# A change to a kernel

A Trainium2 kernel in raw Bass. Each change is traced through the code before it is run; then its result is given, and at the end why.

## The inputs

From the reference program:

~~~python
kernel_name = 'mk_decoder_preln_d4_seqx_r8_3357f6'
~~~

The reference program's inputs, by name, type and shape:

~~~text
x: float32 [8, 128, 128]
ctx_1024: float32 [8, 128, 128]
mask_BxSxS2_bf0: bool [8, 128, 128]
L0_attn_Wq: float32 [128, 1024]
L0_attn_Wkv: float32 [128, 64]
L0_attn_null_kv: float32 [64]
L0_attn_Wout: float32 [1024, 128]
L0_xattn_Wk: float32 [128, 128]
L0_xattn_bk: float32 [128]
L0_xattn_Wq: float32 [128, 128]
L0_xattn_bq: float32 [128]
L0_xattn_Wv: float32 [128, 128]
L0_xattn_bv: float32 [128]
L0_xattn_W1: float32 [128, 512]
L0_xattn_b1: float32 [512]
L0_xattn_W2: float32 [512, 128]
L0_xattn_b2: float32 [128]
L0_ffn_w_gate: float32 [512, 128]
L0_ffn_w_up: float32 [512, 128]
L0_ffn_w_down: float32 [128, 512]
L1_attn_in_proj_w: float32 [644, 128]
L1_attn_conv_w: float32 [384, 4]
L1_attn_conv_b: float32 [384]
L1_attn_init_states: float32 [4, 64, 64]
L1_attn_dt_bias: float32 [4]
L1_attn_A_log: float32 [4]
L1_attn_D: float32 [4]
L1_attn_norm_w: float32 [256]
L1_attn_out_proj_w: float32 [128, 256]
L1_xattn_wq_w: float32 [128, 128]
L1_xattn_wq_b: float32 [128]
L1_xattn_wk_w: float32 [128, 128]
L1_xattn_wk_b: float32 [128]
L1_xattn_wv_w: float32 [128, 128]
L1_xattn_wv_b: float32 [128]
L1_xattn_wo_w: float32 [128, 128]
L1_xattn_wo_b: float32 [128]
L1_ffn_router_scale: float32 [128]
L1_ffn_router_w: float32 [128, 8]
L1_ffn_gating_w: float32 [8, 2, 256, 128]
L1_ffn_linear_w: float32 [8, 256, 128]
L1_ffn_per_expert_scale: float32 [8]
L2_attn_Wq: float32 [128, 768]
L2_attn_Wk: float32 [128, 768]
L2_attn_Wv: float32 [128, 1536]
L2_attn_Wg: float32 [128, 1536]
L2_attn_Wo: float32 [1536, 128]
L2_attn_conv_q: float32 [768, 4]
L2_attn_conv_k: float32 [768, 4]
L2_attn_conv_v: float32 [1536, 4]
L2_attn_Wgk: float32 [128, 12]
L2_attn_Wb: float32 [128, 12]
L2_attn_b_b: float32 [12]
L2_attn_A_log: float32 [12]
L2_attn_dt_bias: float32 [12]
L2_attn_g_norm_weight: float32 [128]
L2_xattn_w_q: float32 [128, 128]
L2_xattn_b_q: float32 [128]
L2_xattn_w_k: float32 [128, 128]
L2_xattn_b_k: float32 [128]
L2_xattn_w_v: float32 [128, 128]
L2_xattn_b_v: float32 [128]
L2_xattn_w_o: float32 [128, 128]
L2_xattn_b_o: float32 [128]
L2_ffn_router_w: float32 [64, 128]
L2_ffn_correction_bias: float32 [64]
L2_ffn_up_w: float32 [64, 128, 64]
L2_ffn_down_w: float32 [64, 64, 128]
L2_ffn_shared_up_w: float32 [128, 256]
L2_ffn_shared_down_w: float32 [256, 128]
L3_attn_w_r: float32 [128, 128]
L3_attn_w_k: float32 [128, 128]
L3_attn_w_v: float32 [128, 128]
L3_attn_w_g: float32 [128, 128]
L3_attn_w_o: float32 [128, 128]
L3_attn_time_maa_k: float32 [128]
L3_attn_time_maa_v: float32 [128]
L3_attn_time_maa_r: float32 [128]
L3_attn_time_maa_g: float32 [128]
L3_attn_time_decay: float32 [16]
L3_attn_time_faaaa: float32 [16]
L3_attn_ln_g: float32 [128]
L3_attn_ln_b: float32 [128]
L3_xattn_Wq: float32 [128, 128]
L3_xattn_Wk: float32 [128, 128]
L3_xattn_Wv: float32 [128, 128]
L3_xattn_Wo: float32 [128, 128]
L3_ffn_W1: float32 [8, 128, 512]
L3_ffn_b1: float32 [8, 512]
L3_ffn_W2: float32 [8, 512, 128]
L3_ffn_b2: float32 [8, 128]
L3_ffn_Wr: float32 [128, 8]
L3_ffn_br: float32 [8]
~~~

## The kernel

This version passes the check below. Parts that the changes do not touch are left out, as marked.

~~~python
import numpy as np
import concourse.bass as bass
from concourse import mybir
F32 = mybir.dt.float32
BF16 = mybir.dt.bfloat16
U8 = mybir.dt.uint8
ALU = mybir.AluOpType
ACT = mybir.ActivationFunctionType
X = mybir.AxisListType.X
B, T, D = 8, 128, 128
H, HD = 16, 8
TOK = B * T
# ... lines 13 to 62 left out
def layer_norm(nc, g, st, loads, awaited):
    norm = Norm(nc, g, st, name="first_")
    with nc.Block() as block:
# ... lines 66 to 69 left out
        def _(dve):
            for half in range(2):
                norm.take_moments(dve, half)
# ... lines 73 to 83 left out
        def _(act):
            for half in range(2):
                norm.keep(act, half, g.bank[half])
# ... lines 87 to 114 left out
class Norm:
# ... lines 116 to 129 left out
    def take_moments(self, dve, half, eps=1e-5):
        nc, g = self.nc, self.g
        if half < self.rooted:
            return
        for n in range(4 * half, 4 * half + 4):
            nc.vector.bn_stats(self.stats[:, n, :], g.x[:, n, :])
        dve.drain()
        for n in range(4 * half, 4 * half + 4):
            nc.vector.bn_aggr(self.moments[:, n, :], self.stats[:, n, :])
        dve.drain()
        b = slice(4 * half, 4 * half + 4)
        nc.vector.tensor_scalar(self.var[:, b], self.moments[:, b, 1], eps, None, ALU.add).then_inc(self.var_ready, 1)
# ... lines 142 to 167 left out
    def keep(self, act, half, bank):
        if half < self.kept:
            return
        self.await_turned(act, half)
        self.nc.scalar.activation(self.g.hT[:, half * HALF:(half + 1) * HALF], bank[:], ACT.Copy).then_inc(self.hT_kept, 1)
# ... lines 173 to 175 left out
def multi_query_attention(nc, g, w, st):
# ... lines 177 to 180 left out
    norm, ahead = Norm(nc, g, st), Norm(nc, g, st, ahead=True)
# ... lines 182 to 190 left out
    bank = g.bank
# ... lines 192 to 212 left out
        j, half = (Q0.index(i), 0) if i in Q0 else (Q1.index(i), 1)
# ... lines 214 to 219 left out
    with nc.Block() as block:
# ... lines 221 to 243 left out
        def _(pe):
# ... lines 245 to 248 left out
            def make_queries(i):
                j, half = (Q0.index(i), 0) if i in Q0 else (Q1.index(i), 1)
                make(i, w["wq"][:, j * 128:(j + 1) * 128], half)
            def make_values(i, half):
                await_kept(pe, i - 4)
                for j in range(4):
                    b = 4 * half + j
                    last = nc.tensor.matmul(part(i)[:, j * DH:(j + 1) * DH], g.hT[:, b * T:(b + 1) * T],
                                            w["wkv2"][:, 0:DH], start=True, stop=True)
                last.then_inc(made, 1)
# ... lines 259 to 323 left out
            make_queries(Q0[0])
            norm.turn(pe, 1, part(3))
            make_queries(Q0[1])
            make_queries(Q0[2])
            make_queries(Q0[3])
            make_values(VAL0, 0)
            scores(0)
            make_queries(Q0[4])
            make_queries(Q0[5])
            make_queries(Q0[6])
            scores(1)
            make_queries(Q0[7])
            make(KV1, w["wkv2"], 1)
            for i in Q1:
                make_queries(i)
            make_values(VAL1, 1)
# ... lines 340 to 367 left out
        def _(act):
# ... lines 369 to 403 left out
            for s in range(2, UNITS + 2):
# ... lines 405 to 408 left out
                if s == 32:
                    ahead.keep(act, 0, bank[4])
# ... lines 411 to 414 left out
        def _(dve):
# ... lines 416 to 421 left out
            def keep_values(i, half):
                dve.wait_ge(made, MADE.index(i) + 1)
                nc.vector.tensor_tensor(kv[:, 4 * half:4 * half + 4, :], rows_of(part(i)[:, 0:4 * DH], 4),
                                        bc(w["null_row"][:, 0:DH], 1, 4), ALU.subtract).then_inc(kept_dve, 1)
# ... lines 426 to 440 left out
                if m >= 4:
                    dve.wait_ge(projected, (m - 4) // 2 + 1)
                nc.vector.tensor_copy(oT[:, m % 4, :], oT_bank).then_inc(oT_kept, 1)
            def add(h):
                dve.wait_ge(projected, h + 1)
                nc.vector.tensor_tensor(g.x[:, h // 2, :], g.x[:, h // 2, :], out_bank(h), ALU.add).then_inc(added, 1)
            dve.wait_ge(g.x_loaded, 16)
            norm.take_moments(dve, 0)
            norm.take_moments(dve, 1)
            norm.scale(dve, 0)
            norm.scale(dve, 1)
            keep_keys(KV0, 0)
            dve.wait_ge(null_done, 1)
            dve.drain()
            nc.vector.tensor_tensor(g.x[:], g.x[:], bc(bank[0][:, 0:D], 1, B), ALU.add).then_inc(null_done, 1)
            keep_queries(Q0[1])
            keep_queries(Q0[3])
            keep_values(VAL0, 0)
            find_shift(0)
            keep_queries(Q0[5])
            keep_queries(Q0[7])
            find_shift(1)
            invert(0)
            keep_keys(KV1, 1)
            keep_queries(Q1[1])
            keep_queries(Q1[3])
            invert(1)
            keep_queries(Q1[5])
            keep_queries(Q1[7])
            keep_values(VAL1, 1)
            for s in range(2, UNITS + 6):
                if s % 2 == 1 and 0 <= s - 7:
                    add((s - 7) // 2)
                if s % 2 == 0 and 0 <= s - 3 < UNITS:
                    keep_turned(s - 3)
                if s < UNITS:
                    find_shift(s)
                if 2 <= s - 1 < UNITS:
                    invert(s - 1)
                if 0 <= s - 4 < UNITS:
                    keep_mixed(s - 4)
                if s == 24:
                    dve.drain()
                    ahead.take_moments(dve, 0)
                if s == 29:
                    dve.wait_ge(norm.turned, 2)
                    ahead.scale(dve, 0)
    g.norm_scaled, g.norm_kept = 1, 1
def small_head_attention(nc, g, w, st, scale, keys_from, shared_mask=None, per_sequence=False, out_weight=None):
    LAST = B + 4
    G = 4
    split = Norm.is_kept(g)
    FIRST = HALF // 2 if split else HALF
    carries = out_weight is not None
    norm = Norm(nc, g, st)
    ahead = Norm(nc, g, st, ahead=True) if carries else None
    ks, values = st.sb("ks", [128, 4, TOK]), st.sb("values", [T, B, H, 4 * HD])
    shift, kT, minus = st.sb("shift", [128, 4]), st.sb("kT", [128, HALF]), st.sb("minus", [128, T])
    slots = values[:].rearrange("p b (j s) (t d) -> p (b j) (s t) d", s=2, d=HD)[:, :, 0::5, :]
    counters = values[:].rearrange("p b (j s) d -> p (b j) (s d)", s=2)[:, :, 2 * HD::4 * HD + 1]
    qT, oT = st.sb("qT", [128, TOK]), st.sb("oT", [128, TOK])
    top, q_first, q_top = st.sb("top", [T, 128]), st.sb("q_first", [128, TOK]), st.sb("q_top", [128, T])
    pT, raw = st.sb("pT", [T, 2, H, T]), st.sb("raw", [128, 2, T])
    inv, o = st.sb("inv", [T, H // 2, 2]), st.sb("o", [T, H // 2, 2, HD])
    (cleared, shift_ready, minus_ready, places_ready, mask_ready, copies_ready, mask_made, mask_kept, q_made, q_kept, q_first_kept, k_made, k_made_too, k_kept, k_kept_by_dve, k_kept_too,
     kT_kept, v_made, v_kept, biased, scored, topped, top_turned, q_topped, flipped, exped, mixed, raw_kept, turned,
     normed, o_turned, oT_kept, projected, added) = (
        st.sem(s) for s in ("cleared", "shift_ready", "minus_ready", "places_ready", "mask_ready", "copies_ready", "mask_made", "mask_kept", "q_made",
                            "q_kept", "q_first_kept", "k_made", "k_made_too", "k_kept", "k_kept_by_dve", "k_kept_too", "kT_kept", "v_made", "v_kept", "biased", "scored",
                            "topped", "top_turned", "q_topped", "flipped", "exped", "mixed", "raw_kept", "turned",
                            "normed", "o_turned", "oT_kept", "projected", "added"))
    bank = g.bank
    score, flip = bank[0:4], bank[4:8]
    k_bank_too = bank[3]
    masked = per_sequence or shared_mask is not None
    if per_sequence:
        places = st.sb("places", [128, 4, T], BF16)
    elif masked:
        copies = st.sb("copies", [T, 4, 4, 32], BF16)
        mask_turned, by_query, by_key = st.sb("mask_turned", [T, T], BF16), st.sb("by_query", [128, 4, T], BF16), st.sb("by_key", [128, 4, T], BF16)
# ... lines 521 to 527 stand in the diff
        return t[:, half * HALF:(half + 1) * HALF]
    with nc.Block() as block:
        @block.sync
        def _(sp):
            start_loads(sp, st.loads, [])
        @block.gpsimd
        def _(pool):
            def scale_mask(n):
                nc.gpsimd.tensor_scalar(g.mask_parts[:, n, :, :], g.mask8[:, n, :, :], NEG, None, ALU.mult).then_inc(mask_ready, 1)
            if per_sequence:
                nc.gpsimd.memset(places[:], 0.0)
                pool.drain()
                for m in range(4):
                    last = nc.gpsimd.tensor_copy(places[:, m, 32 * m:32 * m + 32], g.corner_bf[:])
                last.then_inc(places_ready, 1)
            pool.wait_ge(w.loaded, 16)
            nc.gpsimd.tensor_tensor(shift[:], g.in_group[:], w["bk"].to_broadcast([128, 4]), ALU.mult)
            pool.drain()
            nc.gpsimd.tensor_tensor(shift[:, 0:3], shift[:, 0:3], g.top_row[:, 0:3], ALU.subtract).then_inc(shift_ready, 1)
            norm.invert(pool, 0)
            nc.gpsimd.memset(top[:], 0.0)
            nc.gpsimd.tensor_scalar(minus[:], g.top_row[:, 3:4].to_broadcast([128, T]), -1.0, None, ALU.mult).then_inc(minus_ready, 1)
            norm.invert(pool, 1)
            if per_sequence:
                pool.wait_ge(g.mask_loaded, 64)
                scale_mask(0)
                scale_mask(1)
            for b in range(4):
                nc.gpsimd.memset(values[:, b, :, :], 0.0)
            pool.drain()
            nc.gpsimd.memset(counters[:, 0:32, :], 1.0).then_inc(cleared, 1)
            for b in range(4, B):
                nc.gpsimd.memset(values[:, b, :, :], 0.0)
            pool.drain()
            nc.gpsimd.memset(counters[:, 32:64, :], 1.0).then_inc(cleared, 1)
            if per_sequence:
                for n in range(2, 5):
                    scale_mask(n)
            pool.wait_ge(kT_kept, 1)
            for r in range(4):
                nc.gpsimd.tensor_scalar(ks[:, r, HALF:TOK], kT[:], g.in_group[:, r:r + 1], shift[:, r:r + 1],
                                        ALU.mult, ALU.add).then_inc(k_kept_too, 1)
            if last_bias:
                pool.wait_ge(norm.h_ready, 4 * (2 - norm.scaled))
                nc.gpsimd.tensor_tensor(g.x[:], g.x[:], bc(w["bo"], 1, B), ALU.add).then_inc(biased, 1)
            if per_sequence:
                for n in range(5, B):
                    scale_mask(n)
            if carries:
                ahead.invert(pool, 0)
        @block.tensor
        def _(pe):
            def make_first_keys():
                nc.tensor.matmul(k_bank[0][:, 0:FIRST], w["wk"], keys_from[:, 0:FIRST], start=True, stop=True).then_inc(k_made, 1)
                if split:
                    nc.tensor.matmul(k_bank_too[:, 0:HALF - FIRST], w["wk"], keys_from[:, FIRST:HALF],
                                     start=True, stop=True).then_inc(k_made_too, 1)
            def make_more_keys():
                nc.tensor.matmul(k_bank[1][:], w["wk"], half_of(keys_from, 1), start=True, stop=True).then_inc(k_made, 1)
            def make_values(half):
                nc.tensor.matmul(v_bank[half][:], g.ident, bc(w["bv"], 1, 4), start=True, stop=False, skip_group_check=True)
                for j in range(4):
                    b = 4 * half + j
                    last = nc.tensor.matmul(v_bank[half][:, j * D:(j + 1) * D], g.ctxT[:, b * T:(b + 1) * T], w["wv"],
                                            start=False, stop=True, skip_group_check=True)
# ... lines 593 to 600 stand in the diff
                pe.wait_ge(copies_ready, 1)
                for m in range(4):
                    last = nc.tensor.matmul(mask_banks[1][:, m * T:(m + 1) * T], copies[:, m, :, :].rearrange("p i q -> p (i q)"),
                                            shared_mask, start=True, stop=True)
                last.then_inc(mask_made, 1)
            def repeat_turned_mask():
                pe.wait_ge(mask_kept, 1)
                for m in range(4):
                    last = nc.tensor.matmul(mask_banks[2][:, m * T:(m + 1) * T], copies[:, m, :, :].rearrange("p i q -> p (i q)"),
                                            mask_turned[:], start=True, stop=True)
                last.then_inc(mask_made, 1)
            def scores(n):
                if n == 0:
                    pe.wait_ge(q_kept, 1)
                    pe.wait_ge(q_first_kept, 1)
                    pe.wait_ge(k_kept, 4)
# ... lines 617 to 622 stand in the diff
                if n >= 3:
                    pe.wait_ge(raw_kept, n - 2)
                if n >= 4:
                    pe.wait_ge(oT_kept, n - 3)
                if per_sequence:
                    if n == 0:
                        pe.wait_ge(places_ready, 1)
                    pe.wait_ge(mask_ready, n + 1)
                    for m in range(4):
                        for i in range(G):
                            rows = slice(32 * i, 32 * i + 32)
                            nc.tensor.matmul(score[i][:], places[rows, m, :], bc(g.mask_parts[rows, n, m, :], 1, 4),
                                             start=(m == 0), stop=False, skip_group_check=True)
                elif masked:
                    if n == 0:
                        pe.wait_ge(mask_kept, 3)
                    for m in range(4):
                        for i in range(G):
                            rows = slice(32 * i, 32 * i + 32)
                            nc.tensor.matmul(rows_of(score[i][:], 4)[:, :, 32 * m:32 * m + 32], by_key[rows, m, :],
                                             bc(g.corner_bf[rows, :], 1, 4), start=(m == 0), stop=False, skip_group_check=True)
                for i in range(G):
                    rows = slice(32 * i, 32 * i + 32)
                    nc.tensor.matmul(score[i][:, 0:3 * T], q_first[rows, n * T:(n + 1) * T], ks[rows, 0:3, n * T:(n + 1) * T],
                                     start=not masked, stop=False, skip_group_check=True)
                for i in range(G):
                    rows = slice(32 * i, 32 * i + 32)
                    nc.tensor.matmul(score[i][:, 3 * T:4 * T], qT[rows, n * T:(n + 1) * T], ks[rows, 3, n * T:(n + 1) * T],
                                     start=False, stop=True, skip_group_check=True).then_inc(scored, 1)
            def flip_scores(n):
                pe.wait_ge(q_topped, n + 1)
                if n == 0:
# ... lines 655 to 661 stand in the diff
                if n >= 2:
                    pe.wait_ge(normed, n - 1)
                if n >= 4 and out_weight is not None:
                    pe.wait_ge(added, n - 3)
                if masked:
                    for m in range(4):
                        for i in range(G):
                            rows = slice(32 * i, 32 * i + 32)
                            part = g.mask_parts[rows, n, m, :] if per_sequence else by_query[rows, m, :]
                            nc.tensor.matmul(rows_of(flip[i][:], 4)[:, :, 32 * m:32 * m + 32], part,
                                             bc(g.corner_bf[rows, :], 1, 4), start=(m == 0), stop=False, skip_group_check=True)
                for r in range(4):
                    for i in range(G):
                        rows = slice(32 * i, 32 * i + 32)
                        nc.tensor.matmul(flip[i][:, r * T:(r + 1) * T], ks[rows, r, n * T:(n + 1) * T],
                                         q_top[rows, :] if r < 3 else qT[rows, n * T:(n + 1) * T],
                                         start=(not masked and r == 0), stop=False, skip_group_check=True)
                for i in range(G):
                    rows = slice(32 * i, 32 * i + 32)
                    nc.tensor.matmul(flip[i][:, 3 * T:4 * T], minus[rows, :], q_top[rows, :],
                                     start=False, stop=True, skip_group_check=True).then_inc(flipped, 1)
            def mix_values(n):
                pe.wait_ge(exped, G * (n + 1))
                if n + 2 < B:
                    pe.wait_ge(topped, G * (n + 2) + 1)
                for R in range(2):
                    for s in range(2):
                        for j in range(4):
                            h = 8 * R + 2 * j + s
                            last = nc.tensor.matmul(mix[32 * j:32 * j + 32, R * T:(R + 1) * T], values[:, n, h, :],
                                                    pT[:, n % 2, h, :], start=(s == 0), stop=(s == 1))
                last.then_inc(mixed, 1)
            def turn_out(n):
                pe.wait_ge(normed, n + 1)
                if n + 3 < B:
                    pe.wait_ge(topped, G * (n + 3) + 2)
                if n >= 1:
                    pe.wait_ge(oT_kept, n)
                nc.tensor.transpose(o_bank, o[:].rearrange("p m s d -> p (m s d)"), g.ident).then_inc(o_turned, 1)
            def turn_top(n):
                pe.wait_ge(topped, G * (n + 1))
                nc.tensor.transpose(top_bank, top[:], g.ident).then_inc(top_turned, 1)
            def project(n):
                pe.wait_ge(oT_kept, n + 1)
                if n + 3 < B:
                    pe.wait_ge(exped, G * (n + 3) + 2)
                if n >= 1:
                    pe.wait_ge(added, n)
                nc.tensor.matmul(out_bank, oT[:, n * T:(n + 1) * T], out_weight, start=True, stop=True).then_inc(projected, 1)
            def turn_mixed(n):
                pe.wait_ge(raw_kept, n + 1)
                if n + 1 < B:
                    pe.wait_ge(exped, G * (n + 1) + 1)
                if n >= 1:
                    pe.wait_ge(normed, n)
                for R in range(2):
                    last = nc.tensor.transpose(turned_bank[:, R * T:(R + 1) * T], raw[:, R, :], g.ident)
                last.then_inc(turned, 1)
            pe.wait_ge(w.loaded, 16)
            if shared_mask is not None:
                turn_shared_mask()
            if norm.kept:
                make_queries(0)
                make_first_keys()
            elif keys_here:
                norm.turn(pe, 0, hT_bank[0])
                make_queries(0)
                make_first_keys()
            else:
                make_first_keys()
            if shared_mask is not None:
                repeat_turned_mask()
            make_values(0)
            if not keys_here:
# ... lines 736 to 751 stand in the diff
                if 0 <= k - 1 < B:
                    flip_scores(k - 1)
                if 0 <= k - 2 < B:
                    mix_values(k - 2)
                if k < B:
                    turn_top(k)
                if 0 <= k - 3 < B:
                    turn_out(k - 3)
                if 0 <= k - 4 < B and out_weight is not None:
                    project(k - 4)
                if carries and k == B + 1:
                    ahead.turn(pe, 0, score[2])
                if 0 <= k - 2 < B:
                    turn_mixed(k - 2)
        @block.scalar
        def _(act):
            def keep_keys():
                act.wait_ge(shift_ready, 1)
                act.wait_ge(k_made, 1)
                for r in range(4):
                    nc.scalar.activation(ks[:, r, 0:FIRST], k_bank[0][:, 0:FIRST], ACT.Identity, bias=shift[:, r:r + 1],
                                         scale=g.in_group[:, r:r + 1]).then_inc(k_kept, 1)
            def keep_more_keys():
                act.wait_ge(k_made, 2)
                nc.scalar.activation(kT[:], k_bank[1][:], ACT.Copy).then_inc(kT_kept, 1)
            def keep_queries(half):
                act.wait_ge(q_made, half + 1)
                nc.scalar.activation(half_of(qT, half), q_bank[half][:], ACT.Identity, bias=w["bq"]).then_inc(q_kept, 1)
            def keep_values(half):
                act.wait_ge(cleared, half + 1)
                act.wait_ge(v_made, half + 1)
                nc.scalar.activation(slots[:, 32 * half:32 * half + 32], v_bank[half][:].rearrange("p (m s d) -> p m s d", s=2, d=HD),
                                     ACT.Copy).then_inc(v_kept, 1)
            def weigh(n, banks):
                if n >= 2:
                    act.wait_ge(mixed, n - 1)
                for i in banks:
                    act.wait_ge(flipped, G * n + i + 1)
                    nc.scalar.activation(pT[:, n % 2, 4 * i:4 * i + 4, :], rows_of(flip[i][:], 4), ACT.Exp,
                                         scale=scale).then_inc(exped, 1)
            def keep_out(n):
                act.wait_ge(o_turned, n + 1)
                nc.scalar.activation(oT[:, n * T:(n + 1) * T], o_bank, ACT.Copy).then_inc(oT_kept, 1)
            def keep_raw(n):
                act.wait_ge(mixed, n + 1)
                nc.scalar.activation(raw[:], rows_of(mix[:, 0:2 * T], 2), ACT.Copy).then_inc(raw_kept, 1)
            if norm.kept:
                keep_queries(0)
            elif keys_here:
                norm.keep(act, 0, hT_bank[0])
                keep_queries(0)
            keep_keys()
# ... lines 804 to 814 stand in the diff
            for k in range(1, LAST):
                if 0 <= k - 1 < B:
                    weigh(k - 1, (0, 1))
                if 0 <= k - 2 < B:
                    keep_raw(k - 2)
                if 0 <= k - 3 < B:
                    keep_out(k - 3)
                if 0 <= k - 1 < B:
                    weigh(k - 1, (2, 3))
                if carries and k == B + 2:
                    ahead.keep(act, 0, score[2])
        @block.vector
        def _(dve):
            def keep_shared_mask():
                nc.vector.tensor_copy(copies[:], bc(g.ident_bf[:].rearrange("p (m q) -> p m q", m=4), 2, 4)).then_inc(copies_ready, 1)
                for m, (out, cols) in enumerate(((mask_turned[:], T), (by_query[:].rearrange("p m k -> p (m k)"), HALF),
                                                 (by_key[:].rearrange("p m k -> p (m k)"), HALF))):
                    dve.wait_ge(mask_made, m + 1)
                    nc.vector.tensor_copy(out, mask_banks[m][:, 0:cols]).then_inc(mask_kept, 1)
            def keep_keys():
                dve.wait_ge(shift_ready, 1)
                dve.wait_ge(k_made_too, 1)
                for r in range(4):
                    nc.vector.tensor_scalar(ks[:, r, FIRST:HALF], k_bank_too[:, 0:HALF - FIRST], g.in_group[:, r:r + 1], shift[:, r:r + 1],
                                            ALU.mult, ALU.add).then_inc(k_kept_by_dve, 1)
            def find_top(n):
                if n >= 1:
                    dve.wait_ge(top_turned, n)
                for i in range(G):
                    dve.wait_ge(scored, G * n + i + 1)
                    nc.vector.tensor_reduce(top[:, 32 * i + 24:32 * i + 28], rows_of(score[i][:], 4), X,
                                            ALU.max).then_inc(topped, 1)
            def keep_top(n):
                dve.wait_ge(top_turned, n + 1)
                dve.wait_ge(q_first_kept, n // 4 + 1)
                nc.vector.tensor_tensor(q_top[:], q_first[:, n * T:(n + 1) * T], top_bank, ALU.add).then_inc(q_topped, 1)
            def keep_first_queries(half):
                dve.wait_ge(q_kept, half + 1)
                nc.vector.tensor_scalar(half_of(q_first, half), half_of(qT, half), g.not_last[:], None,
                                        ALU.mult).then_inc(q_first_kept, 1)
            def normalise(n):
                dve.wait_ge(turned, n + 1)
                heads = rows_of(turned_bank[:, 0:2 * T], H // 2)
                nc.vector.reciprocal(inv[:], heads[:, :, 2 * HD:2 * HD + 2])
                dve.drain()
                nc.vector.tensor_tensor(o[:], heads[:, :, 0:2 * HD].rearrange("p m (s d) -> p m s d", s=2),
                                        bc(inv[:], 3, HD), ALU.mult).then_inc(normed, 1)
            def add(n):
                if n == 0 and last_bias:
                    dve.wait_ge(biased, 1)
                dve.wait_ge(projected, n + 1)
# ... lines 866 to 878 stand in the diff
                    dve.drain()
                    ahead.take_moments(dve, 0)
                if carries and k == 9:
                    norm.await_turned(dve, 1)
                    ahead.scale(dve, 0)
# ... lines 884 to 890 stand in the diff
                if 0 <= k - 2 < B:
                    normalise(k - 2)
    if carries:
        g.norm_scaled, g.norm_kept = 1, 1
    return oT, ks
def cross_attention(nc, g, w, st):
    small_head_attention(nc, g, w, st, HD ** -0.5, g.ctxT, out_weight=w["wo"])
def masked_cross_attention(nc, g, w, st):
    small_head_attention(nc, g, w, st, HD ** -0.5, g.ctxT, per_sequence=True, out_weight=w["wo"])
def attention_with_mlp(nc, g, w, st):
    NJ = 4
    bank = g.bank
    oT, hid = small_head_attention(nc, g, w, st, 1.0, g.hT, shared_mask=g.shifted_bf[:, 0, :])
    up, kept, down = st.sem("up"), st.sem("kept"), st.sem("down")
    ahead = Norm(nc, g, st, ahead=True)
    ternary, rows = TernaryWeights(nc, g, st), QuantisedRows(nc, g, st)
    with nc.Block() as block:
        @block.gpsimd
        def _(pool):
            ahead.invert(pool, 0)
        @block.tensor
        def _(pe):
            def raise_to(m):
                j, half = m % NJ, m // NJ
                if m >= 6:
                    pe.wait_ge(kept, m - 5)
                nc.tensor.matmul(bank[m % 6][:], w["w1"][:, j * 128:(j + 1) * 128],
                                 oT[:, half * HALF:(half + 1) * HALF], start=True, stop=True).then_inc(up, 1)
            def bring_down(half):
                pe.wait_ge(kept, NJ * (half + 1))
                if half == 1:
                    pe.wait_ge(ternary.unit_ready, 1)
                for b in range(4 * half, 4 * half + 4):
                    for j in range(NJ):
                        last = nc.tensor.matmul(bank[6 + half][:, (b % 4) * D:(b % 4 + 1) * D],
                                                hid[:, j, b * T:(b + 1) * T], w["w2"][:, j * D:(j + 1) * D],
                                                start=(j == 0), stop=(j == NJ - 1))
                last.then_inc(down, 1)
            raise_to(0)
            raise_to(1)
            raise_to(2)
            ternary.average(pe, bank[7])
            raise_to(3)
            raise_to(4)
            bring_down(0)
            raise_to(5)
            raise_to(6)
            raise_to(7)
            bring_down(1)
        @block.scalar
        def _(act):
            for m in range(2 * NJ):
                j, half = m % NJ, m // NJ
                act.wait_ge(up, m + 1)
                nc.scalar.activation(hid[:, j, half * HALF:(half + 1) * HALF], bank[m % 6][:], ACT.Gelu,
                                     bias=w["b1"][:, j:j + 1]).then_inc(kept, 1)
        @block.vector
        def _(dve):
            def add(half):
                b = slice(4 * half, 4 * half + 4)
                dve.wait_ge(down, half + 1)
                nc.vector.tensor_tensor(g.x[:, b, :], g.x[:, b, :], rows_of(bank[6 + half][:], 4), ALU.add)
            ternary.sum_rows(dve)
            nc.vector.tensor_tensor(g.x[:], g.x[:], bc(w["b2"], 1, B), ALU.add)
            ternary.round_weights(dve, bank[7])
            dve.drain()
            add(0)
            dve.drain()
            ahead.take_moments(dve, 0)
            ahead.scale(dve, 0)
            rows.find_peaks(dve, 0)
            dve.drain()
            nc.vector.tensor_tensor(rows.hf[:], g.h[:, 0:4, :], bc(rows.inv[:, 0:4], 2, D), ALU.mult)
            dve.drain()
            rows.round(dve, 0)
            add(1)
    g.norm_scaled = 1
class TernaryWeights:
    def __init__(self, nc, g, st):
        self.nc, self.g, self.w = nc, g, g.packs["L0_ffn"]
# ... lines 971 to 1023 left out
class SoftmaxRouter:
    E = 8
    def __init__(self, nc, g, w, st):
# ... lines 1027 to 1029 left out
        self.logit, self.best, self.keep = st.sb("logit", [T, B, E]), st.sb("best", [T, B, 8]), st.sb("keep", [T, B, E])
# ... lines 1031 to 1060 left out
        for half in range(2):
# ... lines 1062 to 1064 left out
    def vector(self, dve):
        nc, g, w, E = self.nc, self.g, self.w, self.E
        logit, best, keep, total = self.logit, self.best, self.keep, self.total
# ... lines 1068 to 1073 left out
        nc.vector.tensor_tensor(keep[:], logit[:], best[:, :, 1:2].to_broadcast([T, B, E]), ALU.is_ge)
# ... lines 1075 to 1078 left out
        nc.vector.tensor_tensor(keep[:], keep[:], logit[:], ALU.mult)
        dve.drain()
        nc.vector.tensor_reduce(total[:], keep[:], X, ALU.add)
# ... lines 1082 to 1084 left out
        nc.vector.tensor_tensor(self.combine[:], keep[:], bc(total[:], 2, E), ALU.mult).then_inc(self.routed, 1)
    def add_biases(self, dve):
        dve.wait_ge(self.biases, 1)
        for half in range(2):
            b = slice(4 * half, 4 * half + 4)
            self.nc.vector.tensor_tensor(self.g.x[:, b, :], self.g.x[:, b, :], rows_of(self.g.bank[6 + half][:], 4), ALU.add)
class RenormedRouter:
    E = 8
    def __init__(self, nc, g, w, st):
# ... lines 1094 to 1098 left out
        self.logit, self.best, self.keep = st.sb("logit", [T, B, E]), st.sb("best", [T, B, 8]), st.sb("keep", [T, B, E])
# ... lines 1100 to 1129 left out
    def vector(self, dve):
        nc, g, w, E = self.nc, self.g, self.w, self.E
        logit, best, keep, total, fix = self.logit, self.best, self.keep, self.total, self.fix
# ... lines 1133 to 1139 left out
        nc.vector.tensor_tensor(keep[:], logit[:], best[:, :, 1:2].to_broadcast([T, B, E]), ALU.is_ge)
# ... lines 1141 to 1144 left out
        nc.vector.tensor_tensor(keep[:], keep[:], logit[:], ALU.mult)
        dve.drain()
        nc.vector.tensor_reduce(total[:], keep[:], X, ALU.add)
# ... lines 1148 to 1154 left out
        nc.vector.tensor_tensor(keep[:], keep[:], bc(total[:], 2, E), ALU.mult)
        dve.drain()
        nc.vector.tensor_tensor(self.combine[:], keep[:], bc(w["expert_scale"], 1, B), ALU.mult)
# ... lines 1158 to 1247 left out
def many_experts(nc, g, w, st):
# ... lines 1249 to 1251 left out
    norm, route = Norm(nc, g, st), GroupedRouter(nc, g, w, st)
    bank = g.bank
# ... lines 1254 to 1264 left out
        half, j = k // PER_HALF, k % PER_HALF
        return half, j < SHARED, (TILES + j if j < SHARED else j - SHARED)
    def weighed_before(k):
        half, j = k // PER_HALF, k % PER_HALF
        return TILES * half + max(j - SHARED, 0)
    with nc.Block() as block:
# ... lines 1271 to 1348 left out
        def _(act):
# ... lines 1350 to 1364 left out
            for half in range(2):
                norm.keep(act, half, bank[6 + half])
# ... lines 1367 to 1380 left out
        def _(dve):
# ... lines 1382 to 1394 left out
            for half in range(2):
                norm.take_moments(dve, half)
# ... lines 1397 to 1416 left out
def gated_experts(nc, g, w, st):
    E, TILES = 8, 2
    norm, route = Norm(nc, g, st), RenormedRouter(nc, g, w, st)
    bank = g.bank
# ... lines 1421 to 1426 left out
    with nc.Block() as block:
# ... lines 1428 to 1469 left out
        def _(act):
            norm.keep(act, 0, bank[6])
            for m in range(UNITS):
                half, ex, u = unit(m)
                if m == 1:
                    norm.keep(act, 1, out[0])
# ... lines 1476 to 1483 left out
        def _(dve):
# ... lines 1485 to 1503 left out
            norm.take_moments(dve, 0)
            norm.take_moments(dve, 1)
# ... lines 1506 to 1514 left out
def wide_experts(nc, g, w, st):
    E, TILES = 8, 4
    norm, route = Norm(nc, g, st), SoftmaxRouter(nc, g, w, st)
    bank = g.bank
# ... lines 1519 to 1526 left out
    with nc.Block() as block:
# ... lines 1528 to 1570 left out
        def _(act):
# ... lines 1572 to 1574 left out
            norm.keep(act, 0, out[0])
            norm.keep(act, 1, out[1])
# ... lines 1577 to 1589 left out
        def _(dve):
# ... lines 1591 to 1600 left out
            norm.take_moments(dve, 0)
            norm.take_moments(dve, 1)
# ... lines 1603 to 1610 left out
def ternary_ffn(nc, g, w, st):
    INNER, PAIRS = HALF, B // 2
    bank, wq, unit = g.bank, g.ternary_wq, g.ternary_unit
    norm, ahead = Norm(nc, g, st), Norm(nc, g, st, ahead=True)
# ... lines 1615 to 1624 left out
    with nc.Block() as block:
# ... lines 1626 to 1717 left out
        def _(dve):
# ... lines 1719 to 1744 left out
            norm.take_moments(dve, 1)
# ... lines 1746 to 1764 left out
            ahead.take_moments(dve, 0)
# ... lines 1766 to 1769 left out
def time_mix(nc, g, w, st):
    bank = g.bank
    QUARTERS, PAIR, GROUP = B // 2, 2 * T, 4
    norm, ahead = Norm(nc, g, st), Norm(nc, g, st, ahead=True)
# ... lines 1774 to 1786 left out
    names = ("cleared", "padded", "weights_blended", "rate_ready", "decays", "root_ready", "consts_turned", "consts_kept",
             "group_sums", "centering_ready", "r_made", "r_kept", "k_made", "k_kept", "v_made", "v_kept", "g_made", "g_kept",
             "scored", "decayed", "mixed", "y_kept", "c_made", "c_kept", "var_made", "var_ready", "rstd_ready", "rstd_turned",
             "rstdT_kept", "spread", "scaled", "gated", "made", "added")
    (cleared, padded, weights_blended, rate_ready, decays, root_ready, consts_turned, consts_kept, group_sums, centering_ready,
     r_made, r_kept, k_made, k_kept, v_made, v_kept, g_made, g_kept, scored, decayed, mixed, y_kept, c_made, c_kept, var_made,
     var_ready, rstd_ready, rstd_turned, rstdT_kept, spread, scaled, gated, made, added) = (st.sem(x) for x in names)
    R, K, V, G = range(4)
    turn_bank, r_bank, k_bank, v_bank, g_bank = bank[0:2], (bank[2], bank[7]), (bank[3], bank[6]), (bank[4], bank[7]), bank[6:8]
# ... lines 1796 to 1802 left out
    with nc.Block() as block:
# ... lines 1804 to 1842 left out
        def _(pe):
# ... lines 1844 to 1854 left out
            def project_values(half):
                for j in range(4):
                    b = 4 * half + j
                    at = v_bank[half][:, j * D:(j + 1) * D]
# ... lines 1859 to 1870 left out
            def mix(n):
                q = n // 2
                if n % 4 == 0:
                    pe.wait_ge(v_kept, n // 4 + 1)
# ... lines 1875 to 1925 left out
            project_T(K, k_bank[0], k_made, 0)
# ... lines 1927 to 1929 left out
            for n in range(B + 1):
# ... lines 1931 to 1943 left out
                if n == 0:
# ... lines 1945 to 1947 left out
                    project_T(K, k_bank[1], k_made, 1)
# ... lines 1949 to 1954 left out
                if n == 2:
                    pe.wait_ge(v_kept, 2)
# ... lines 1957 to 1968 left out
        def _(act):
# ... lines 1970 to 1981 left out
            def keep_k(half):
                act.wait_ge(k_made, half + 1)
                nc.scalar.activation(kT[:, cols(half)], k_bank[half][:], ACT.Copy).then_inc(k_kept, 1)
            def keep_values(half):
                act.wait_ge(cleared, half + 1)
                act.wait_ge(v_made, half + 1)
                nc.scalar.activation(slots[:, 4 * half:4 * half + 4].rearrange("p b j s d -> p (b j) s d"),
                                     v_bank[half][:].rearrange("p (m s d) -> p m s d", s=4, d=HD), ACT.Copy).then_inc(v_kept, 1)
# ... lines 1990 to 2028 left out
            keep_values(0)
            keep_r(1)
            keep_k(1)
            keep_values(1)
# ... lines 2033 to 2045 left out
        def _(dve):
# ... lines 2047 to 2097 left out
            norm.take_moments(dve, 0)
            norm.take_moments(dve, 1)
# ... lines 2100 to 2125 left out
            ahead.take_moments(dve, 0)
# ... lines 2127 to 2144 left out
def state_space(nc, g, w, st):
    norm, ahead = Norm(nc, g, st), Norm(nc, g, st, ahead=True)
# ... lines 2147 to 2149 left out
    bank = g.bank
# ... lines 2151 to 2179 left out
    with nc.Block() as block:
# ... lines 2181 to 2310 left out
        def _(act):
# ... lines 2312 to 2343 left out
            for half in range(2):
                norm.keep(act, half, bank[4 + half])
# ... lines 2346 to 2356 left out
            for s in range(B + 3):
# ... lines 2358 to 2365 left out
                if s == B + 1:
                    ahead.keep(act, 0, seg[0])
        @block.vector
        def _(dve):
# ... lines 2370 to 2410 left out
            norm.take_moments(dve, 0)
            norm.take_moments(dve, 1)
# ... lines 2413 to 2438 left out
            for s in range(B + 3):
# ... lines 2440 to 2449 left out
                if s == B - 1:
                    dve.drain()
                    ahead.take_moments(dve, 0)
# ... lines 2453 to 2456 left out
def delta_rule(nc, g, w, st):
    norm, ahead = Norm(nc, g, st), Norm(nc, g, st, ahead=True)
# ... lines 2459 to 2462 left out
    bank, banks = g.bank, g.banks
# ... lines 2464 to 2557 left out
    with nc.Block() as block:
# ... lines 2559 to 2614 left out
                last = nc.gpsimd.tensor_copy(pick[:, i, 2 * i:2 * i + 2], g.const["half"])
# ... lines 2616 to 2891 left out
        def _(act):
# ... lines 2893 to 2990 left out
            norm.keep(act, 0, bank[6])
            norm.keep(act, 1, bank[7])
# ... lines 2993 to 3017 left out
            for hg in range(GROUPS):
# ... lines 3019 to 3037 left out
                for s in range(B + 3):
# ... lines 3039 to 3060 left out
                    if not more and s == B:
                        ahead.keep(act, 0, bank[5])
        @block.vector
        def _(dve):
# ... lines 3065 to 3215 left out
            norm.take_moments(dve, 0)
            norm.take_moments(dve, 1)
# ... lines 3218 to 3246 left out
            for hg in range(GROUPS):
# ... lines 3248 to 3265 left out
                for s in range(B + 3):
# ... lines 3267 to 3286 left out
                    if not more and s == 6:
                        dve.drain()
                        ahead.take_moments(dve, 0)
# ... lines 3290 to 3307 left out
    g.bank = [g.banks[:, n, :] for n in range(8)]
# ... lines 3309 to 3507 left out
~~~

## The check

Each version is built for the chip and then run in the instruction-level simulator with its race detector on. The run must end, and the outputs must be finite and agree with the reference within bounds. A version can fail by a data race, a semaphore race, a deadlock, NaN or inf, wrong values, a read of memory that it has not written, or a refusal by the build. The simulator fills memory that was never written with NaN and refuses most reads of bytes that still belong to an earlier tile. The race detector takes semaphore waits and drains, with what follows from them, as order. Queue order serves between TensorE's matmuls and transposes, except in the row-tile case below; on another engine it does not order a compute instruction's write after an earlier compute instruction's read, whatever the distance. It also counts as data races, when nothing orders them, two engines on one PSUM bank and 32-partition quadrant, reads included; two matmuls from different row tiles of one tiling mode into one bank and quadrant; and two Pool instructions in which different Q7 cores both read or both write the same 16 partitions, the cores being counted from each operand's start partition. A wait on an engine's compute instruction covers its earlier compute instructions. Most reads of SBUF or PSUM bytes last written under another tensor's name are refused, padding included.

## Change 1, to the kernel above

~~~diff
--- before.py
+++ after.py
@@ -521,7 +521,7 @@
     mask_banks = bank[4], bank[5], bank[6]
     mix, o_bank, top_bank = bank[0], bank[1][:, 0:T], bank[3][:, 0:T]
     turned_bank, out_bank = bank[4], bank[5][:, 0:D]
-    hT_bank, q_bank, k_bank, v_bank = (bank[0], bank[4]), (bank[2], bank[7]), (bank[1], bank[6]), (bank[7], bank[5])
+    hT_bank, q_bank, k_bank, v_bank = (bank[0], bank[4]), (bank[2], bank[4]), (bank[1], bank[6]), (bank[7], bank[5])
     keys_here = keys_from is g.hT
     last_bias = "bo" in w.places and out_weight is not None
     def half_of(t, half):
@@ -593,8 +593,6 @@
                 last.then_inc(v_made, 1)
             def make_queries(half):
                 norm.await_kept(pe, half)
-                if half == 1:
-                    pe.wait_ge(v_kept, 1)
                 nc.tensor.matmul(q_bank[half][:], w["wq"], half_of(g.hT, half), start=True, stop=True).then_inc(q_made, 1)
             def turn_shared_mask():
                 nc.tensor.matmul(mask_banks[0][:, 0:T], shared_mask, g.ident_bf[:], start=True, stop=True).then_inc(mask_made, 1)
@@ -617,6 +615,7 @@
                 if n == 0 and split:
                     pe.wait_ge(k_kept_by_dve, 4)
                 if n == 4:
+                    pe.wait_ge(q_first_kept, 2)
                     pe.wait_ge(k_kept_too, 4)
                 if n >= 1:
                     pe.wait_ge(q_topped, n)
@@ -655,7 +654,6 @@
                     pe.wait_ge(v_kept, 2)
                     pe.wait_ge(kT_kept, 1)
                     pe.wait_ge(q_kept, 2)
-                    pe.wait_ge(q_first_kept, 2)
                     pe.wait_ge(minus_ready, 1)
                 if n >= 1:
                     pe.wait_ge(exped, G * n)
@@ -736,16 +734,21 @@
                 make_more_keys()
             if shared_mask is not None:
                 pe.wait_ge(mask_kept, 3)
-            make_values(1)
+            if not split:
+                make_values(1)
             if not norm.kept and not keys_here:
                 norm.turn(pe, 0, hT_bank[0])
                 make_queries(0)
             scores(0)
             norm.turn(pe, 1, hT_bank[1])
+            if split:
+                make_values(1)
+                turn_top(0)
             make_queries(1)
             if keys_here:
                 make_more_keys()
-            turn_top(0)
+            if not split:
+                turn_top(0)
             for k in range(1, LAST):
                 if k < B:
                     scores(k)
@@ -804,11 +807,18 @@
             if not norm.kept and not keys_here:
                 norm.keep(act, 0, hT_bank[0])
                 keep_queries(0)
-            keep_values(0)
-            if not keys_here:
-                keep_more_keys()
-            keep_values(1)
-            norm.keep(act, 1, hT_bank[1])
+            if split:
+                if not keys_here:
+                    keep_more_keys()
+                keep_values(0)
+                norm.keep(act, 1, hT_bank[1])
+                keep_values(1)
+            else:
+                keep_values(0)
+                if not keys_here:
+                    keep_more_keys()
+                keep_values(1)
+                norm.keep(act, 1, hT_bank[1])
             keep_queries(1)
             if keys_here:
                 keep_more_keys()
@@ -866,13 +876,15 @@
                 nc.vector.tensor_tensor(g.x[:, n, :], g.x[:, n, :], out_bank, ALU.add).then_inc(added, 1)
             if shared_mask is not None:
                 keep_shared_mask()
+            norm.take_moments(dve, 0)
+            norm.take_moments(dve, 1)
             if split:
                 keep_keys()
-            norm.take_moments(dve, 0)
-            norm.take_moments(dve, 1)
+                keep_first_queries(0)
             norm.scale(dve, 0)
             norm.scale(dve, 1)
-            keep_first_queries(0)
+            if not split:
+                keep_first_queries(0)
             dve.wait_ge(minus_ready, 1)
             for k in range(LAST):
                 if carries and k == 8:
@@ -884,7 +896,7 @@
                 if k < B:
                     find_top(k)
                     keep_top(k)
-                if k == 0:
+                if k == 1:
                     keep_first_queries(1)
                 if 0 <= k - 4 < B and out_weight is not None:
                     add(k - 4)
~~~

### Trace

1. Hunks in order.
- `q_bank[1]` goes from bank[7] to bank[4], which is also `hT_bank[1]`, `mask_banks[0]`, `turned_bank` and `flip[0]`.
- `make_queries(1)` loses its `v_kept` 1 wait.
- `scores(4)` gains `q_first_kept` 2.
- `flip_scores(0)` loses `q_first_kept` 2.
- PE: under `split`, `make_values(1)` (bank[5]) moves after `norm.turn(pe, 1, ...)`, and `turn_top(0)` (bank[3]) moves before `make_queries(1)`.
- ACT: under `split`, the order becomes more keys (if not `keys_here`), values 0, hT half 1, values 1, queries 1.
- DVE prologue: moments come before `keep_keys`, and under `split` `keep_first_queries(0)` comes before the scales.
- DVE loop: `keep_first_queries(1)` moves from k=0 to k=1.

2. Is bank[4] free when `make_queries(1)` writes it? Its first user here is `norm.turn(pe, 1, hT_bank[1])`, read by `norm.keep(act, 1, hT_bank[1])`, which increments `hT_kept`. `make_queries(1)` begins with `norm.await_kept(pe, half)`. The body is left out, but the matmul reads hT half 1, which that same activation writes, so the await on half 1 must cover it. The activation's completion then covers its read of bank[4]. With a shared mask, bank[4] also held `mask_banks[0]`, and `pe.wait_ge(mask_kept, 3)` stands before both.

3. Who reads and reuses bank[4] next? ACT `keep_queries(1)` waits `q_made` 2 and increments `q_kept` to 2. The next PE write is `flip_scores(0)` into flip[0], behind `pe.wait_ge(q_kept, 2)`. `turn_mixed(0)` comes only at k=2. PE cannot meet ACT in this bank.

4. Bank[7] lost its guard in `make_queries(1)`. It now holds only `v_bank[0]` before the flips. `keep_values(0)` reads it and raises `v_kept` to 1. The next write is flip[3] in `flip_scores(0)`, after `v_kept` 2. Both increments are ACT's, in either branch in the order values 0, values 1, so 2 means both are finished. That wait also covers bank[5], alias flip[1]. `kT_kept` 1 covers bank[6], alias flip[2].

5. Does anything before flip 0 need `q_first` half 1? `flip_scores(n)` reads `ks`, `q_top`, `qT`, `minus` and the masks. `q_top` is ordered by `q_topped` n+1. The columns `n * T` of `q_first` reach half 1 only at n=4, since HALF is 4*T = 512. `scores(4)` now waits `q_first_kept` 2 before its matmuls. `keep_top(4)` waits 4//4+1 = 2 on DVE. For n=1..3, `scores` and `keep_top` need only half 0, covered by the value 1 at n=0. The semaphore has DVE as its one incrementer, first half 0, then half 1.

6. Can the later `keep_first_queries(1)` stall the loop? DVE k=0: `find_top(0)` takes scored 1..4 and topped reaches 4; `keep_top(0)` waits `top_turned` 1. DVE k=1: `find_top(1)` waits `top_turned` 1 and scored 5..8, then `keep_top(1)` waits `top_turned` 2. PE k=1: `scores(1)` waits `q_topped` 1, then `flip_scores(0)` waits `q_kept` 2, then `turn_top(1)` waits topped 8. None of these needs `q_first_kept` 2. Then DVE passes `q_kept` 2, already met, and raises `q_first_kept` to 2. PE at k=4 needs that value, three trips later. `mix_values(0)` at k=2 waits topped 9, which DVE k=2 gives from `scores(2)`, issued first at PE k=2. At k=7 and in the tail no new wait is met.

7. Split prologue, as a cross-engine walk. PE: `make_queries(0)`, `make_first_keys()`, optional repeated mask, `make_values(0)`, more keys when not `keys_here`, `scores(0)`. ACT: `keep_queries(0)` gives `q_kept` 1, `keep_keys` gives `k_kept` 4 and needs Pool's `shift_ready`. When not `keys_here`, `keep_more_keys` needs `k_made` 2, issued before `scores(0)`. `keep_values(0)` needs `cleared` 1. Pool reaches that after `norm.invert(pool, 1)`, which rests on moments DVE now computes before any PE-dependent wait other than the mask copies. No circle so far. The shown lines put `make_more_keys()` ahead of `scores(0)` when not `keys_here`.

8. DVE in that prologue: `keep_keys` waits `shift_ready` and `k_made_too`, both produced without the norm scale. `keep_first_queries(0)` waits `q_kept` 1, ACT's first action. Then come the two scales. `scores(0)` gets `k_kept_by_dve` 4 and `q_first_kept` 1 before those scales, then `norm.turn(pe, 1)` waits for half 1's scaled rows. With a shared mask, `keep_shared_mask` needs the third `mask_made`, after `make_first_keys()`; PE gets there without DVE beyond `copies_ready` and `mask_kept` 1. That closes too.

9. ACT then sits in `norm.keep(act, 1, ...)`, awaiting the turn. PE issues the turn, then `make_values(1)` without any wait on ACT's values, then `turn_top(0)` waiting topped 4. DVE gives that after scales and `minus_ready`, and Pool sets `minus_ready` before `invert(1)`. ACT does keep 1, then `keep_values(1)` with `v_made` 2, already issued, and `cleared` 2, for which Pool waits on nothing from ACT: its `kT_kept` wait follows. Then `make_queries(1)` and `keep_queries(1)` pair. For `keys_here`, `make_more_keys` follows on PE and `keep_more_keys` follows on ACT; Pool then proceeds.

10. Bank[3] under the earlier `turn_top(0)`: DVE read `k_bank_too` there, released by `k_kept_by_dve` 4 before scores. topped 4 marks DVE's reading of score[3] done, so the transpose does not meet a reader. `keep_top(0)` reads bank[3] while PE writes only bank[4], or bank[6] with `keys_here`. `scores(1)` waits `q_topped` 1. Row tiles add nothing: `turn_top(0)` can start only after all four `scored` increments have landed.

11. Does moving moments ahead of `keep_keys` lose a drain that something needed? `take_moments` drains between `bn_stats`, `bn_aggr` and the var step, all kept. `keep_keys` writes `ks`, whose readers wait `k_kept_by_dve`. `q_first` half 0 is reread in `keep_top`, behind its own `dve.wait_ge(q_first_kept, ...)`. The scale body is left out, but its inputs `moments` are drained before var. `top` is overwritten by `find_top(1)` after `top_turned` 1. `q_top` is overwritten by `keep_top(1)` after `top_turned` 2, which on PE follows `flip_scores(0)`.

12. The non-split path keeps the old PE and ACT order: both value kept steps precede `norm.keep(act, 1)`, and its `make_queries(1)` goes to bank[4] under step 2. Its DVE order is also the old one apart from the k=1 move. All matmuls still write 512 fp32 columns or fewer in one PSUM bank, and no tensor is added, so build rules and space are untouched.

13. Weighing: no fault was found. The riskiest access is the query matmul reusing bank[4] right after ACT's hT read; `norm.await_kept(pe, half)` closes it on entry and `pe.wait_ge(q_kept, 2)` on exit. The second is `q_first` half 1, closed by `pe.wait_ge(q_first_kept, 2)` at n=4. The remaining doubt lies in the omitted Norm bodies. The version is expected to pass.

Verdict before the run: it passes the check (chance of passing: 93 in 100).

### Result

The version passed the check. It also gave the right result on a Trainium2 chip.

## Why change 1 passed

A near version deadlocked:

~~~text
DeadlockException: Deadlock detected!
simulate(): machine quiescent with 49 timeline(s) still parked — deadlock:
  core 0 I-1697: parked on SemWait { wait: SyncWait { sync_type: semaphore, id: 140, ant_name: Some("L0_xattn_kT_kept"), wait_mode: sem_ge_imm, wait_value: Some(1), wait_reg: None }, receive_overhead_ns: 35 }
  core 0 I-1769: parked on SemWait { wait: SyncWait { sync_type: semaphore, id: 123, ant_name: Some("L0_xattn_norm_hT_kept"), wait_mode: sem_ge_imm, wait_value: Some(1), wait_reg: None }, receive_overhead_ns: 29 }
[cut]
~~~

From that version to this one:

~~~diff
--- before.py
+++ after.py
@@ -745,9 +745,8 @@
                 make_values(1)
                 turn_top(0)
-                make_queries(1)
-            else:
-                make_queries(1)
-                if keys_here:
-                    make_more_keys()
+            make_queries(1)
+            if keys_here:
+                make_more_keys()
+            if not split:
                 turn_top(0)
             for k in range(1, LAST):
@@ -810,5 +809,6 @@
                 keep_queries(0)
             if split:
-                keep_more_keys()
+                if not keys_here:
+                    keep_more_keys()
                 keep_values(0)
                 norm.keep(act, 1, hT_bank[1])
~~~

The easiest place to break is the `split` prologue when the keys come from `g.hT`. There PE's `make_more_keys()` matmul reads hT half 1, so it must follow `norm.keep(act, 1, hT_bank[1])`, and ACT must not await it earlier.

Two places keep this right. ACT guards the early `keep_more_keys()` with `if not keys_here:` and calls it after `keep_queries(1)` otherwise. PE runs `if keys_here:` / `make_more_keys()` on both paths.

The near version called `keep_more_keys()` unconditionally under `split`, and its PE had no `make_more_keys()` there when `keys_here` holds. ACT then waits `k_made` 2 ahead of keeping hT half 1. That fits the message: the parked wait on `L0_xattn_norm_hT_kept` 1 is likely PE's in `make_queries(1)`, and the one on `L0_xattn_kT_kept` 1 likely Pool's, since PE stopped at `make_queries(1)` has not reached `flip_scores(0)`.

With `keys_here` false the differing lines yield the same program, so the parked layer likely had it true; the caller behind the name is not printed. Repairing PE alone would still leave a circle by the code (not run): ACT awaits keys, and PE awaits hT before making them.

The rule comes from the code: `act.wait_ge(k_made, 2)` needs two key matmuls that raise `k_made`, the second behind the kept hT.

The trace in hindsight. The forecast was right. Step 9 decided it: it walks ACT through keep 1, values 1 and queries 1, and for `keys_here` places `make_more_keys` on PE and `keep_more_keys` on ACT after them, which is the order the near version lacked.

Recounted: `mix_values(0)` waits topped 4*2+1 = 9, `keep_top(4)` waits 4//4+1 = 2, and half 1 of `q_first` starts at n = 4.

Steps 2, 7 and 11 rested partly on left-out lines: `await_kept`, `norm.invert` and `norm.scale`. The passing run settles these for the checker, and the chip run gave the right result as well.

To carry over. When a prologue is reordered under one flag, trace each combination with the other flags: every wait needs its producer emitted on that path, and that producer must not itself await something the waiting engine does later.
